# A change to a kernel

A Trainium2 kernel in Tile. Each change is traced through the code before it is run; then its result is given, and at the end why.

## The inputs

From the reference program:

~~~python
kernel_name = 'mk_gnn_resnorm_d1_gnn_r8_d3ed68'
~~~

The reference program's inputs, by name, type and shape:

~~~text
x: float32 [12500, 256]
src: int32 [212500]
dst: int32 [212500]
L0_gnn_W_gc: float32 [256, 256]
L0_gnn_b_gc: float32 [256]
L0_gnn_W_res: float32 [256, 256]
L0_gnn_b_res: float32 [256]
L0_gnn_Wg: float32 [256, 64]
L0_gnn_bg: float32 [64]
L0_gnn_w1: float32 [64, 256, 512]
L0_gnn_b1: float32 [64, 512]
L0_gnn_w2: float32 [64, 512, 256]
L0_gnn_b2: float32 [64, 256]
L0_gnn_gamma: float32 [256]
L0_gnn_beta: float32 [256]
~~~

## The kernel

This version passes the check below. Parts that the changes do not touch are left out, as marked.

~~~python
import heapq
from contextlib import ExitStack
import concourse.bass as bass
import concourse.tile as tile
from concourse import mybir
from concourse._compat import with_exitstack
F32 = mybir.dt.float32
F16 = mybir.dt.float16
BF16 = mybir.dt.bfloat16
I32 = mybir.dt.int32
U32 = mybir.dt.uint32
AF = mybir.ActivationFunctionType
ALU = mybir.AluOpType
AX = mybir.AxisListType
PSUM = bass.MemoryType.PSUM
DRAM = bass.MemoryType.DRAM
P = 128
N = 12500
D = 256
H = 512
E = 64
# ... lines 22 to 24 left out
NT = (N + P - 1) // P
NP = NT * P
RAG = N - (NT - 1) * P
# ... lines 28 to 32 left out
GR = 12
HG = 14
HC = HG * GR
HE = HC * P
# ... lines 37 to 39 left out
UG = HG + NL
MC = UG * GR
# ... lines 42 to 47 left out
NC = MC + SC
# ... lines 49 to 56 left out
NPW = 2 * NP // PW
# ... lines 58 to 60 left out
NOWHERE = 2 * NP
# ... lines 62 to 64 left out
H_STEP = (GR * P * N << 5) // M
L_STEP = (L * N << 5) // M
S_STEP = (SE * N << 5) // M
L_FROM = [(HE + b * BE) * N // M for b in range(NB)]
S_FROM = [(HE + b * BE + BL * L) * N // M for b in range(NB - 1)]
# ... lines 70 to 74 left out
        return L_FROM[b] + ((L_STEP * i) >> 5)
    b, i = divmod(g - UG, SB)
    return S_FROM[b] + ((S_STEP * i) >> 5)
def first_node(g):
    return min(max(center(g) - SL, 0), N - W)
def last_node(g):
    return min(center(g) + SL, N - W)
TD = max((last_node(g + 1) + W - 1) // P - first_node(g) // P + 1 for g in range(0, NG, 2))
TU = 16
TOKENS = [
    64, 62, 56, 45, 45, 44, 42, 41, 40, 40, 38, 38, 38, 37, 37, 36,
    35, 34, 33, 32, 31, 30, 30, 29, 28, 27, 26, 26, 25, 25, 24, 24,
# ... lines 87 to 93 stand in the diff
OUTSIDE = 1000000.0
GROUPS = [(t, 7) for t in range(0, 91, 7)] + [(91, 6)]
D2 = D + 2
LOADS = [(t, 8) for t in range(0, 96, 8)] + [(96, 1), (97, 1)]
DL = D + E
@with_exitstack
def gnn_moe_kernel(
    ctx: ExitStack,
    tc: tile.TileContext,
    x: bass.AP,
    src: bass.AP,
    dst: bass.AP,
    w_gc: bass.AP,
    w_res: bass.AP,
    b_gc: bass.AP,
    b_res: bass.AP,
    wg: bass.AP,
    bg: bass.AP,
    wpack: bass.AP,
    b2: bass.AP,
    gamma: bass.AP,
    beta: bass.AP,
    out: bass.AP,
):
    nc = tc.nc
    V, S, T, GP = nc.vector, nc.scalar, nc.tensor, nc.gpsimd
    DVE, SP = mybir.EngineType.DVE, mybir.EngineType.SP
    dram = ctx.enter_context(tc.tile_pool(name="dram", bufs=1, space=DRAM))
    const = ctx.enter_context(tc.tile_pool(name="const", bufs=1))
    h_d = dram.tile([N, D], F32, name="h_d")
    x2_d = dram.tile([N, D2], F32, name="x2_d")
    acc_d = dram.tile([1 + NPW, P, PW], F32, name="acc_d")
    early_d = dram.tile([NC2, P, 2, D], F32, name="early_d")
    z_d = dram.tile([NP + 4 * 2 * P, D], F32, name="z_d")
    def rows(t):
        return P if t < NT - 1 else RAG
    def whole(ap):
        return ap[: (NT - 1) * P].rearrange("(t p) d -> p t d", p=P)
    def part_of(ap, t0, n):
        if t0 < NT - 1:
            return whole(ap)[:, t0 : t0 + n]
        return ap[t0 * P : N].rearrange("(t p) d -> p t d", t=1)
    diff = const.tile([P, P], I32)
    GP.iota(diff, pattern=[[1, P]], base=0, channel_multiplier=-1)
    ident = const.tile([P, P], F32)
    V.tensor_scalar(ident, diff, 0.0, None, op0=ALU.is_equal)
    before = const.tile([P, P], BF16)
    V.tensor_scalar(before, diff, 0.0, None, op0=ALU.is_gt)
    below = const.tile([P, E], F32)
    V.tensor_scalar(below, diff[:, :E], 0.0, None, op0=ALU.is_lt)
# ... lines 144 to 147 left out
    lane_b = const.tile([P, P], BF16)
    GP.iota(
        lane_b, pattern=[[1, P]], base=0, channel_multiplier=0,
# ... lines 151 to 154 left out
    slots = const.tile([P, NSLOT], F16)
    GP.iota(
        slots, pattern=[[1, NSLOT]], base=0, channel_multiplier=0,
# ... lines 158 to 165 left out
    V.scalar_tensor_tensor(steps, ident, 0.5, steps, op0=ALU.mult, op1=ALU.add)
# ... lines 167 to 170 left out
    r_in = const.tile([P, NT], F32)
    deg_in = const.tile([P, NT + TD], F32)
    V.memset(deg_in, 0.0)
    def rsqrt(pool, o, d, tag=""):
        shape = [d.shape[0], d.shape[1]]
# ... lines 176 to 193 left out
    route = ctx.enter_context(tc.tile_pool(name="route", bufs=1))
# ... lines 195 to 197 left out
    snd = route.tile([P, NSLOT], BF16)
    slot, sorted_ = tables[:, 0], tables[:, 1]
    accp = ctx.enter_context(tc.tile_pool(name="acc", bufs=1))
    acc = accp.tile([P, 2 * NP], F32)
# ... lines 202 to 204 left out
    edge = edge_stack.enter_context(tc.tile_pool(name="edge", bufs=1))
    wcat = edge.tile([P, 4, DL], F32)
    bias = edge.tile([P, DL], F32)
    src_col = edge.tile([P, NC], I32)
    rel = edge.tile([P, NC], F32)
# ... lines 210 to 222 left out
    line = line_stack.enter_context(tc.tile_pool(name="line", bufs=1))
# ... lines 224 to 227 left out
    def early_row(c):
# ... lines 229 to 239 left out
        if c % 2:
            early["wait"].append((c, t))
    def stored():
        c, t = early["wait"].pop(0)
# ... lines 244 to 252 left out
    with ExitStack() as stack:
        one = stack.enter_context(tc.tile_pool(name="e_one", bufs=1))
        two = stack.enter_context(tc.tile_pool(name="e_two", bufs=2))
        ps1 = stack.enter_context(tc.tile_pool(name="e_ps1", bufs=1, space=PSUM))
        ps2 = stack.enter_context(tc.tile_pool(name="e_ps2", bufs=2, space=PSUM))
        hot_stack = stack.enter_context(ExitStack())
        sp = hot_stack.enter_context(tc.tile_pool(name="d_one", bufs=1))
        hp = hot_stack.enter_context(tc.tile_pool(name="d_hot", bufs=2))
# ... lines 261 to 298 left out
        last = HC - P
# ... lines 300 to 308 left out
        def columns(g):
# ... lines 310 to 527 left out
        T.matmul(deg, steps, s_sb, start=False, stop=True)
# ... lines 529 to 599 left out
    def squeeze(bit, a, n, q):
        by = 1 << bit
        lo = max(a, by)
# ... lines 603 to 614 left out
    with ExitStack() as stack:
        two = stack.enter_context(tc.tile_pool(name="h_two", bufs=2))
        ps2 = stack.enter_context(tc.tile_pool(name="h_ps2", bufs=2, space=PSUM))
# ... lines 618 to 621 left out
        held = []
# ... lines 623 to 637 left out
        for i, (t0, n) in enumerate(pieces):
            r = rows(t0)
            xt = xs[:r, t0 : t0 + n]
# ... lines 641 to 657 left out
        V.tensor_reduce(bad_s, bad, axis=AX.X, op=ALU.add)
# ... lines 659 to 669 left out
        with tc.If(unfit > 0):
            V.memset(acc, 0.0)
            def everywhere(e, n):
# ... lines 673 to 683 left out
                GP.indirect_dma_start(
# ... lines 685 to 687 left out
                    in_offset=bass.IndirectOffsetOnAxis(ap=s_c[:, :1], axis=0),
                )
                with tc.For_i(0, NT, 1) as t:
                    o_c = two.tile([P, P], F32, name="o_c")
                    V.tensor_scalar(o_c, lane, d_c, None, op0=ALU.is_equal)
                    V.tensor_scalar_add(d_c, d_c, float(-P))
                    p_c = ps2.tile([P, 4, P], F32, name="p_c")
                    for h in range(2):
                        T.matmul(
                            p_c[:, h], r_c[:, h * P : (h + 1) * P], o_c, start=True, stop=True
                        )
                    T.matmul(p_c[:, 2, 0:1], o_c, ones_f[:, 0:1], start=True, stop=True)
                    m = acc2[:, :, bass.ds(t * P, P)]
                    V.tensor_add(m, p_c[:, 0:2], m)
                    m = deg_in[:, bass.ds(t, 1)]
# ... lines 703 to 706 left out
            V.memset(rel[:, :HC], -1.0)
            V.memset(rel[:, MC:], -1.0)
            V.memset(fits[:, 0:1], 0.0)
            V.memset(fits[:, 1:2], -1.0)
            nc.sync.dma_start(
                acc_d[1:].rearrange("a p f -> p a f"), acc.rearrange("p (a f) -> p a f", f=PW)
            )
    line_stack.close()
    with ExitStack() as stack:
        ps3 = stack.enter_context(tc.tile_pool(name="s_ps3", bufs=2, space=PSUM))
        ps2 = stack.enter_context(tc.tile_pool(name="s_ps2", bufs=2, space=PSUM))
        ps1 = stack.enter_context(tc.tile_pool(name="s_ps1", bufs=1, space=PSUM))
        inner = stack.enter_context(ExitStack())
        one = inner.enter_context(tc.tile_pool(name="s_one", bufs=1))
        hp = inner.enter_context(tc.tile_pool(name="s_hot", bufs=5))
        two = inner.enter_context(tc.tile_pool(name="s_two", bufs=2))
        RR = 4
        ring = []
        for i in range(5):
            r = one.tile([P, RR, D2], F32, name=f"ring{i}")
            V.memset(r[:, :, D : D + 1], 1.0)
            V.memset(r[:, :, D + 1 :], 0.0)
            ring.append(r)
        again_ = []
        for i in range(2):
            r = one.tile([P, 2, D2], F32, name=f"again{i}")
            V.memset(r[:, :, D : D + 1], 1.0)
            V.memset(r[:, :, D + 1 :], 0.0)
            again_.append(r)
        factor = one.tile([P, SC], F32)
        spare = tables.rearrange("p a b c -> p (a b c)").bitcast(F32)
# ... lines 738 to 745 stand in the diff
            return min(LAG, max(1, (MC - 10 - t) // 12))
        def later(t, f, k=1):
            lag = lag_at(t)
            heapq.heappush(todo, (t + k * lag, len(given_at), f))
            given_at.append(t)
        given_at = []
        queue = {"gp": [], "pp": []}
        def take(name, t, f):
            queue[name].append(f)
            if len(queue[name]) == 1:
                later(t, f)
        def give(name, t):
            queue[name].pop(0)
            if queue[name]:
                later(t, queue[name][0])
# ... lines 761 to 766 left out
        laid_to = [HC]
        OR = 4
        turning, to_turn = [0], []
        def hold(t, f):
            to_turn.append(f)
            next_turn(t)
        def next_turn(t):
            while to_turn and turning[0] < 2:
                turning[0] += 1
                to_turn.pop(0)(t)
        def free_turn(t):
            turning[0] -= 1
            next_turn(t)
        o_of, o_last, row_last = {}, {}, {}
        p_of, s_of = {}, {}
        def one_hot(c):
            assert c < laid_to[0]
            u, j = divmod(c, OR)
            if j == 0:
                o_of[u] = hp.tile([P, OR, W], F32, name="o")
            o_last[u] = V.tensor_scalar(
                o_of[u][:, j], lane, rel[:, c : c + 1], None, op0=ALU.is_equal
            )
        def row(c):
# ... lines 791 to 793 left out
            i = GP.indirect_dma_start(
# ... lines 795 to 797 left out
                in_offset=bass.IndirectOffsetOnAxis(ap=src_col[:, c : c + 1], axis=0),
# ... lines 799 to 852 left out
        def numbers(g, s, t):
# ... lines 854 to 860 left out
            for i in range(2):
                V.tensor_scalar(
                    shift[:, i], lane, low[:, g - 1 + i : g + i], None, op0=ALU.is_equal
# ... lines 864 to 867 left out
            V.tensor_tensor(
                e, til[:, :, g - 1 : g + 1].rearrange("p i g -> p g i"),
                num.to_broadcast([P, 2, TD]), op=ALU.mult,
            )
            later(t, lambda t: hold(t, lambda t: turn(g, s, (shift, e), t)))
        def turn(g, s, deg, t):
            q = ps2.tile([P, 4 * P], F32, name="q")
            for h in range(2):
                T.transpose(q[:, h * P : (h + 1) * P], s[:, g % 2, h * P : (h + 1) * P], ident)
            if deg:
                shift, e = deg
                for i in range(2):
                    T.matmul(
                        q[:, 2 * P : 2 * P + TD], shift[:, i], e[:, i], start=i == 0, stop=i == 1
                    )
            later(t, lambda t: to_nodes(g, q, t))
        begins = {}
        begun = [0]
        added = {"main": 0, "again": UG}
        started = [-100]
        def to_nodes(g, q, t):
            which = "main" if g < UG else "again"
            if g % 4 == 0 or which not in begins:
                n = min(4 - g % 4, (UG if g < UG else NG) - g)
                _, r = nc.values_load_multi_w_load_instructions(
# ... lines 893 to 895 left out
                    max_val=N - W,
                    skip_runtime_bounds_check_because="n0_row is clamped where it is made",
                )
                begins[which] = g, r
            n0 = nc.s_assert_within(
                begins[which][1][g - begins[which][0]], first_node(g), last_node(g),
                skip_runtime_bounds_check_because="n0_row is clamped where it is made",
            )
            m = acc2[:, :, bass.ds(n0, W)]
            V.tensor_add(m, q[:, : 2 * P].rearrange("p (h n) -> p h n", h=2), m)
            if g % 2 == 0:
                free_turn(t)
                return
            k = first_node(g - 1) // P
            V.tensor_add(deg_in[:, k : k + TD], q[:, 2 * P : 2 * P + TD], deg_in[:, k : k + TD])
            free_turn(t)
            added[which] = g + 1
            ready = NT
            if added["main"] < UG:
                ready = first_node(added["main"]) // P
# ... lines 916 to 950 stand in the diff
            def scales(t):
                a = v["rsq_r"][:, :n]
                V.reciprocal(a, a)
                b = of("rsq_q", [P, 2])[:, :n]
                V.tensor_mul(b, a, a)
# ... lines 956 to 979 stand in the diff
                of("i8", [P, 2, 8], U32)
# ... lines 981 to 1054 stand in the diff
                    junk = of("junk", [P, E])
                    for k in range(2):
                        V.scalar_tensor_tensor(
                            junk[:r], lane[:r, :E], v["ix"][:r, i, k : k + 1], ahead[:r],
                            op0=ALU.is_equal, op1=ALU.mult, accum_out=v["rk"][:r, i, k : k + 1],
                        )
                give("pp", t)
                codes(t)
# ... lines 1063 to 1088 stand in the diff
                )
                lo = v["lo"][:r, i, k : k + 1]
                vals = two.tile([P, 2, P], BF16, name="vals", bufs=4)
                V.tensor_scalar(
                    vals[:r, 0], lane_b[:r], lo, float(P * (1 + t0 + i + k * NT)),
                    op0=ALU.is_equal, op1=ALU.mult,
                )
                V.tensor_scalar(
                    vals[:r, 1], lane_b[:r], lo, part[:r], op0=ALU.is_equal, op1=ALU.mult
# ... lines 1098 to 1110 stand in the diff
        def squeeze_all():
            steps_of = []
            for i in range(1, BITS):
                for a in range(0, L, 4 * P):
                    n = min(4 * P, L - a)
                    steps_of += squeeze(i, a, n, scratch[:NL, :n])
            for a in range(0, GR * P, 4 * P):
                v = slice(a, a + 4 * P)
                for k, to in enumerate(l_out):
                    q = scratch[:NL]
                    steps_of += [
                        lambda v=v, q=q, k=k: V.tensor_scalar(
                            q, l_w[:, v], 9, (1 << 14) - 1,
                            op0=ALU.arith_shift_right, op1=ALU.bitwise_and,
# ... lines 1125 to 1127 left out
                        lambda v=v, q=q, to=to: S.copy(to[:, v], q),
                    ]
            return steps_of
        def lay(j, which, t):
            squeezed[0] = True
            v = l_out[which]
            q = ps2.tile([P, 4 * P], F32, name="q").rearrange("p (a b) -> p a b", b=P)
            for i in range(4):
                T.transpose(
                    q[:, i, :NL], v[:, (j + i) * P : (j + i + 1) * P], ident[:NL, :NL]
                )
            at_row(t + 4, lambda t: laid(j, which, q, t))
        def laid(j, which, q, t):
            to = by_group((src_col, rel)[which][:, HC:MC])[:, :, j : j + 4].rearrange("p g a -> p a g")
            if which == 0:
                S.activation(to, q[:, :, :NL], AF.Copy, scale=fits[:, 0:1])
                free_turn(t)
            else:
                S.activation(
                    to, q[:, :, :NL], AF.Identity, scale=fits[:, 0:1], bias=fits[:, 1:2]
                )
                free_turn(t)
                if j == GR - 4:
                    for i in range(0, NL * GR, 4 * P):
                        at_row(t + 4 + i // P, lambda t, i=i: marks(i))
        def marks(i):
            c = HC + i
            n = min(4 * P, MC - c)
            laid_to[0] = c + n
            V.tensor_single_scalar(
                mark[:, i : i + n], rel[:, c : c + n], MARK - 0.5, op=ALU.is_gt
            )
            V.scalar_tensor_tensor(
                rel[:, c : c + n], mark[:, i : i + n], float(-MARK), rel[:, c : c + n],
                op0=ALU.mult, op1=ALU.add,
            )
        def at_row(c, f):
            heapq.heappush(todo, (c, len(given_at), f))
            given_at.append(c)
# ... lines 1167 to 1213 left out
        def look_up(k, wide, t):
# ... lines 1215 to 1220 left out
            at_row(t + 2, lambda t: factors(k, wide, p_r, t))
        def factors(k, wide, p_r, t):
            for i in range(2):
                c = 2 * k + i
                V.scalar_tensor_tensor(
                    wide[:, i * P : i * P + NT], lane[:, :NT], high[:, c : c + 1], p_r[:, i],
                    op0=ALU.is_equal, op1=ALU.mult, accum_out=factor[:, c : c + 1],
                )
            free_turn(t)
            for i in range(2):
                c = 2 * k + i
                V.tensor_scalar(
                    wide[:, i * P : (i + 1) * P], lane, rel[:, MC + c : MC + c + 1], None,
                    op0=ALU.is_equal,
                )
            at_row(t + 2, lambda t: scaled(k, wide, t))
        def scaled(k, wide, t):
            r = again_[k % 2]
            for i in range(2):
                c = 2 * k + i
                S.activation(r[:, i, :D], r[:, i, :D], AF.Copy, scale=factor[:, c : c + 1])
            at_row(t + 2, lambda t: sum_again(k, 0, wide, t))
        def sum_again(k, i, wide, t):
            g, j = divmod(2 * k + i, SR)
            T.matmul(
                p_again, wide[:, i * P : (i + 1) * P], again_[k % 2][:, i],
                start=j == 0, stop=j == SR - 1,
            )
            if j == SR - 1:
                at_row(t + 2, lambda t: out_of(UG + g, t))
            if i == 1 and k + 2 < NC2:
                at_row(max(t + 1, fetch_at[k + 2]), lambda t: fetch_again(k + 2, t))
            if i == 0:
                if j == SR - 1:
                    at_row(t + 4, lambda t: sum_again(k, 1, wide, t))
# ... lines 1256 to 1259 left out
        }):
            AHEAD = 12
            fetch(0)
            cleared([0, NPW // 2])
            for i in range(1, NPW // 2):
                at_row(20 + 20 * i, lambda t, i=i: cleared(
                    [j for j in (i, NPW // 2 + i) if j < NPW - 4]
                ))
            at_row(40, lambda t: nc.sync.dma_start(z_d[N:NP], acc_d[0][: NP - N, :D]))
            for i in range(2):
                at_row(50 + 10 * i, lambda t, i=i: nc.sync.dma_start(
                    z_d[NP + i * 4 * P : NP + (i + 1) * 4 * P].rearrange(
                        "(p r) d -> p (r d)", r=4
# ... lines 1273 to 1278 stand in the diff
            for c in range(MC):
                row(c)
                if c + AHEAD < MC:
                    one_hot(c + AHEAD)
                while todo and todo[0][0] <= c:
                    heapq.heappop(todo)[2](c)
            while todo:
# ... lines 1286 to 1304 stand in the diff
    over_n = route.tile([1, 1], I32)
    with ExitStack() as stack:
        one = stack.enter_context(tc.tile_pool(name="b_one", bufs=1))
        ps1 = stack.enter_context(tc.tile_pool(name="b_ps1", bufs=1, space=PSUM))
        junk = one.tile([E, E], F32)
        cnt = one.tile([E, 1], F32)
        V.scalar_tensor_tensor(
            junk, total[:E], 1.0, ident[:E, :E], op0=ALU.mult, op1=ALU.mult, accum_out=cnt
        )
        pos = one.tile([E, 2], F32)
        V.tensor_scalar(
            junk, total[:E], cnt, None, op0=ALU.is_gt, op1=ALU.add, accum_out=pos[:, 0:1]
        )
        V.scalar_tensor_tensor(
            junk, total[:E], cnt, below[:E], op0=ALU.is_equal, op1=ALU.mult,
# ... lines 1320 to 1322 left out
        perm = one.tile([E, E], F32)
        V.tensor_scalar(perm, lane[:E, :E], pos[:, 0:1], None, op0=ALU.is_equal)
        V.tensor_copy(pos[:, 0:1], part[:E])
        V.tensor_scalar_min(pos[:, 1:2], cnt, float(CAP))
        ord_p = ps1.tile([1, 2, E], F32)
        for k in range(2):
            T.matmul(ord_p[:, k], pos[:, k : k + 1], perm, start=True, stop=True)
        V.tensor_copy(exp_row, ord_p[:, 0])
        V.tensor_scalar_mul(exp8_row, ord_p[:, 0], float(RPE))
        V.tensor_copy(total[0:1], ord_p[:, 1])
    with ExitStack() as stack:
        wp = stack.enter_context(tc.tile_pool(name="w", bufs=3))
        one = stack.enter_context(tc.tile_pool(name="x_one", bufs=1))
        two = stack.enter_context(tc.tile_pool(name="x_two", bufs=2))
        ps1 = stack.enter_context(tc.tile_pool(name="x_ps1", bufs=1, space=PSUM))
        ps2 = stack.enter_context(tc.tile_pool(name="x_ps2", bufs=2, space=PSUM))
        REGS = 4
        def load(e):
            w = wp.tile([P, WROW], F32, name="w")
            nc.sync.dma_start(w, wpack[bass.ds(e, 1)].rearrange("a p f -> p (a f)"))
            bb = wp.tile([P, D], F32, name="bb")
            nc.sync.dma_start(bb, b2[bass.ds(e, 1)].to_broadcast([P, D]))
            return w, bb
        def overfull():
            room = one.tile([1, E], F32)
            at = 0
            for b in sorted(set(TOKENS), reverse=True):
                V.memset(room[:, at : at + TOKENS.count(b)], float(b * TU))
                at += TOKENS.count(b)
            V.tensor_tensor(room, total[0:1], room, op=ALU.is_gt)
            some = one.tile([1, 1], F32)
            V.tensor_reduce(some, room, axis=AX.X, op=ALU.add)
            V.tensor_copy(over_n, some)
        def gather(at, m):
            xg = []
            for k in range(0, m, P):
                r = min(P, m - k)
                k //= P
                g = two.tile([P, D2], F32, name="xg", bufs=16)
                GP.indirect_dma_start(
                    out=g[:r],
                    out_offset=None,
                    in_=x2_d,
                    in_offset=bass.IndirectOffsetOnAxis(ap=at[:r, 0, k : k + 1], axis=0),
                )
                xg.append(g[:r])
            return xg
        def turn(xg):
            xtp = ps1.tile([P, 2, 4 * P], F32, name="xtp")
            for k, g in enumerate(xg):
                r = g.shape[0]
                for c in range(2):
                    T.transpose(
                        xtp[:, c, k * P : k * P + r], g[:, c * P : (c + 1) * P], ident[:r, :r]
                    )
            m = k * P + r
            xT = two.tile([P, 2, 4 * P], F32, name="xT")
            V.tensor_copy(xT[:, :, :m], xtp[:, :, :m])
            return xT
        def hidden(w, xT, m):
            w1 = w[:, : 2 * H].rearrange("p (c h) -> p c h", h=H)
            h1 = two.tile([P, 4, 4 * P], F32, name="h1")
            for j in range(4):
                hp = ps2.tile([P, 4 * P], F32, name="hp", bufs=4)
                for c in range(2):
                    T.matmul(
                        hp[:, :m], w1[:, c, j * P : (j + 1) * P], xT[:, c, :m],
                        start=c == 0, stop=c == 1,
                    )
                S.activation(
                    h1[:, j, :m], hp[:, :m], AF.Gelu,
                    bias=w[:, 2 * H + 4 * D + j : 2 * H + 4 * D + j + 1],
                )
            return h1
        def gates_of(xg, second):
            gate = two.tile([P, 4], F32, name="gate", bufs=4)
            for k, g in enumerate(xg):
                r = g.shape[0]
                V.scalar_tensor_tensor(
                    gate[:r, k : k + 1], second[:r, k : k + 1], g[:, D + 1 :], g[:, D : D + 1],
                    op0=ALU.mult, op1=ALU.add,
                )
# ... lines 1405 to 1427 stand in the diff
                st = GP.indirect_dma_start(
                    out=z_d,
                    out_offset=bass.IndirectOffsetOnAxis(
                        ap=at[:r, 1, k : k + 1], axis=0
                    ),
                    in_=yo[:r],
                    in_offset=None,
                    compute_op=ALU.add,
                )
# ... lines 1437 to 1456 stand in the diff
            for j in range(k):
                m = (n - b + k - j - 1) // (k - j)
                parts.append((i, b, min(m * P, TOKENS[i] * TU - b * P)))
                b += m
        AHEAD = 3
        xg, given = {}, {}
# ... lines 1463 to 1478 stand in the diff
                        skip_runtime_bounds_check_because="exp8_row is an order of the experts",
# ... lines 1480 to 1495 stand in the diff
        def turned(q):
            i, b, m = parts[q]
            gate[q] = gates_of(xg[q], snd_sorted[:, i * RPE + b : i * RPE + b + 4])
            return turn(xg.pop(q))
        gate = {}
        snd_sorted = one.tile([P, NSLOT], F32)
# ... lines 1502 to 1507 stand in the diff
                    t0, n = LOADS[(q - 6) // 4]
                    r = rows(t0)
                    nc.sync.dma_start(xs[:r, t0 : t0 + n], part_of(x, t0, n))
                h1 = hidden(given[i][0], xT, m)
                if q + AHEAD < len(parts):
                    begin(q + AHEAD)
                if q + 1 < len(parts):
                    xT = turned(q + 1)
                outputs(*given[i], table(q), gate.pop(q), h1, m, f"expert{i}")
                if q == 16:
                    overfull()
        with tc.If(nc.values_load(over_n[0:1, 0:1]) > 0):
            for a in range(NT):
                r = rows(a)
                again = two.tile([P, D], F32, name="yo", bufs=6)
                nc.sync.dma_start(again[:r], x2_d[a * P : a * P + r, :D])
                nc.sync.dma_start(z_d[a * P : a * P + r], again[:r])
            with tc.For_i(0, E, 1) as e:
                w, bb = load(e)
                at = two.tile([P, 2, RPE], I32, name="at")
                V.tensor_copy(at, slot[:, :, bass.ds(e * RPE, RPE)])
                second = two.tile([P, RPE], F32, name="second")
                V.tensor_copy(second, snd[:, bass.ds(e * RPE, RPE)])
                for b in range(0, RPE, 4):
                    ab = at[:, :, b : b + 4]
                    g = gather(ab, 4 * P)
                    gb = gates_of(g, second[:, b : b + 4])
                    outputs(w, bb, ab, gb, hidden(w, turn(g), 4 * P), 4 * P, None)
    with ExitStack() as stack:
        one = stack.enter_context(tc.tile_pool(name="f_one", bufs=1))
        two = stack.enter_context(tc.tile_pool(name="f_two", bufs=2))
        zq = stack.enter_context(tc.tile_pool(name="f_z", bufs=1))
        ps1 = stack.enter_context(tc.tile_pool(name="f_ps1", bufs=1, space=PSUM))
        ps2 = stack.enter_context(tc.tile_pool(name="f_ps2", bufs=5, space=PSUM))
# ... lines 1542 to 1546 left out
        z3 = z_d[:NP].rearrange("(t p) d -> p t d", p=P)
# ... lines 1548 to 1552 left out
        S.activation(stat[:, 0, 0, 0:1], ones_f[:, 0:1], AF.Sqrt)
        def feature(t, h, n=1):
            u, i = divmod(t, 8)
            if t == NT - 1:
                u, i = u + 1, 0
            return homes[u][:, i : i + n, h * P : (h + 1) * P]
        for t0, n in [(0, 4), (4, 4)] + LOADS[1:]:
            r = rows(t0)
            u, i = (t0 // 8, t0 % 8) if t0 < NT - 1 else (len(homes) - 1, 0)
# ... lines 1562 to 1564 left out
            for b in range(0, n, 4) if t0 < NT - 2 else [-1]:
                for h in range(2):
                    q = ps2.tile([P, 4, P], F32, name="q")
                    at = 0
# ... lines 1569 to 1602 left out
        base = one.tile([P, 2], F32)
# ... lines 1604 to 1610 left out
        for g, units in enumerate(sets):
# ... lines 1612 to 1614 left out
            at = 0
            for u in units:
# ... lines 1617 to 1625 left out
                for i in range(0, n, 2):
                    k = min(2, n - i)
                    q = ps2.tile([P, 4, P], F32, name="q")
                    for j in range(k):
                        t = t0 + i + j
                        for h in range(2):
                            to, y = q[:r, 2 * j + h], feature(t, h)[:, 0, :r]
# ... lines 1633 to 1658 left out
            at = 0
            for u in units:
# ... lines 1661 to 1663 left out
                for i in range(n):
                    S.activation(
                        z[:, i], z[:, i], AF.Identity,
                        bias=m[:r, at : at + 1], scale=rs[:r, at : at + 1],
# ... lines 1668 to 1672 left out
def kernel(**inputs):
# ... lines 1674 to 1678 left out
    w2 = a["w2"].reshape(E, 4, P, D).transpose(0, 2, 1, 3).reshape(E, P, 4 * D)
    b1 = a["b1"].reshape(E, 4, P).transpose(0, 2, 1)
    given = {
# ... lines 1682 to 1708 left out
~~~

## The check

Each version is built for the chip and then run in the instruction-level simulator with its race detector on. The run must end, and the outputs must be finite and agree with the reference within bounds. A version can fail by a data race, a semaphore race, a deadlock, NaN or inf, wrong values, a read of memory that it has not written, or a refusal by the build. The simulator fills memory that was never written with NaN and refuses most reads of bytes that still belong to an earlier tile. Tile gives a tile its slot at its first write; tiles of one tag take their slots in the order in which the code first writes them, while other ready work may be reordered; a deadlock over slots is found when the kernel is built. The race detector takes semaphore waits and drains, with what follows from them, as order. Queue order serves between TensorE's matmuls and transposes, except in the row-tile case below; on another engine it does not order a compute instruction's write after an earlier compute instruction's read, whatever the distance. It also counts as data races, when nothing orders them, two engines on one PSUM bank and 32-partition quadrant, reads included; two matmuls from different row tiles of one tiling mode into one bank and quadrant; and two Pool instructions in which different Q7 cores both read or both write the same 16 partitions, the cores being counted from each operand's start partition. A wait on an engine's compute instruction covers its earlier compute instructions. Most reads of SBUF or PSUM bytes last written under another tensor's name are refused, padding included.

## Change 1, to the kernel above

~~~diff
--- before.py
+++ after.py
@@ -87,7 +87,6 @@
     24, 24, 23, 22, 22, 22, 21, 21, 21, 21, 20, 20, 19, 19, 19, 18,
     18, 18, 17, 16, 16, 16, 15, 15, 14, 14, 13, 13, 13, 13, 12, 11,
 ]
-TURN = 96
 RPE = CAP // P
 NSLOT = E * RPE
 WROW = 2 * H + 4 * D + 4
@@ -738,8 +737,19 @@
         tab = ps1.tile([P, NSLOT], F32, name="tab")
         banks = [ps1.tile([P, 4 * P], F32, name=f"bank{i}") for i in range(2)]
         gps = [b[:, :DL] for b in banks]
-        p_again = ps1.tile([P, D2], F32, name="p_again")
+        banks.append(ps1.tile([P, 4 * P], F32, name="bank2"))
+        p_again = banks[2][:, :D2]
+        gps.append(banks[2][:, :DL])
         pps = [b[:, DL : DL + 2 * E].rearrange("p (k e) -> p k e", e=E) for b in banks]
+        END = NT - 3
+        y_end = rel[:, HC : HC + 3 * DL].rearrange("p (i c) -> p i c", i=3)
+        spots = {"at": HC}
+        def spot(n, dt=F32):
+            a = spots["at"]
+            k = n // 2 if dt == BF16 else n
+            spots["at"] = a + k
+            v = src_col[:, a : a + k]
+            return v if dt == I32 else v.bitcast(dt)
         LAG = 11
         todo = []
         def lag_at(t):
@@ -916,35 +926,48 @@
             if added["again"] < NG:
                 ready = min(ready, first_node(added["again"]) // P)
             while begun[0] < NT:
-                n = 2 if begun[0] < NT - 2 else 1
+                n = 1 if begun[0] == 0 else 2 if begun[0] < END else 3
                 if begun[0] + n > ready:
                     break
                 at = max(t, started[0] + max(6, 2 * lag_at(t) + 2))
                 started[0] = at
-                if at > t:
+                if n < 3 and at > t:
                     at_row(at, lambda t, t0=begun[0], n=n: nodes(t0, n, t))
                 else:
                     nodes(begun[0], n, t)
                 begun[0] += n
         xts = {}
         def fetch(t0):
-            if t0 >= NT:
+            if t0 >= END:
                 return
-            n, r = (2, P) if t0 < NT - 2 else (1, rows(t0))
+            n = 2 if t0 else 1
             xts[t0] = two.tile([P, 2, D], F32, name="xt", bufs=3)
-            S.dma_start(xts[t0][:r, :n], x[t0 * P : t0 * P + (n - 1) * P + r].rearrange(
-                "(t p) d -> p t d", p=r))
+            S.dma_start(xts[t0][:, :n], x[t0 * P : (t0 + n) * P].rearrange("(t p) d -> p t d", p=P))
         def nodes(t0, n, t):
-            r = rows(t0)
-            fetch(t0 + n)
-            xt = xts.pop(t0)
+            last = n == 3
+            at_row(t + 12, lambda t: fetch(t0 + n))
             v = {}
-            d_in = two.tile([P, 2], F32, name="d_in")
-            d_in = d_in[:, :n]
+            def of(name, shape, dt=F32, bufs=None):
+                if last and shape[1] == 2:
+                    m = 1
+                    for k in shape[2:]:
+                        m *= k
+                    o = spot(3 * m, dt)
+                    if len(shape) == 3:
+                        o = o.rearrange("p (a b) -> p a b", a=3)
+                else:
+                    o = two.tile(shape, dt, name=name, bufs=bufs)
+                v[name] = o
+                return o
+            d_in = of("d_in", [P, 2])[:, :n]
             V.tensor_scalar_max(d_in, deg_in[:, t0 : t0 + n], 1.0)
-            def of(name, shape, dt=F32, bufs=None):
-                v[name] = two.tile(shape, dt, name=name, bufs=bufs)
-                return v[name]
+            def by_rows(to, of):
+                k = n if not last else 2
+                nc.sync.dma_start(
+                    to[t0 * P : (t0 + k) * P].rearrange("(t p) d -> p t d", p=P), of[:, :k]
+                )
+                if last:
+                    nc.sync.dma_start(to[(t0 + k) * P : N], of[:RAG, k])
             def square_root(t):
                 S.activation(of("rsq_r", [P, 2])[:, :n], d_in, AF.Sqrt)
                 later(t, scales)
@@ -956,24 +979,25 @@
                 V.tensor_mul(b, b, d_in)
                 V.tensor_scalar(b, b, -0.5, 1.5, op0=ALU.mult, op1=ALU.add)
                 V.tensor_mul(r_in[:, t0 : t0 + n], a, b)
+                if last:
+                    both_done(t)
+                    return
                 V.tensor_mul(of("root", [P, 2])[:, :n], d_in, r_in[:, t0 : t0 + n])
                 later(t, scale)
             def scale(t):
                 for i in range(n):
-                    S.activation(xt[:r, i], xt[:r, i], AF.Copy, scale=v["root"][:r, i : i + 1])
+                    S.activation(xt[:, i], xt[:, i], AF.Copy, scale=v["root"][:, i : i + 1])
                 later(t, lambda t: hold(t, turn_x))
             def turn_x(t):
                 v["q"] = ps2.tile([P, 4 * P], F32, name="q")
                 q = v["q"].rearrange("p (i k n) -> p i k n", i=2, k=2)
                 for i in range(n):
                     for k in range(2):
-                        T.transpose(
-                            q[:, i, k, :r], xt[:r, i, k * P : (k + 1) * P], ident[:r, :r]
-                        )
+                        T.transpose(q[:, i, k], xt[:, i, k * P : (k + 1) * P], ident)
                 later(t, turned)
             def turned(t):
                 q = v.pop("q").rearrange("p (i k n) -> p i k n", i=2, k=2)
-                S.copy(of("xT", [P, 2, 2, P])[:, :n, :, :r], q[:, :n, :, :r])
+                S.copy(of("xT", [P, 2, 2, P])[:, :n], q[:, :n])
                 free_turn(t)
                 of("y", [P, 2, DL])
                 of("top", [P, 2, 8])
@@ -981,74 +1005,80 @@
                 take("gp", t, dense)
             def dense(t):
                 for i in range(n):
-                    a = (t0 + i) * P
+                    a, r = (t0 + i) * P, rows(t0 + i)
                     for k in range(2):
                         T.matmul(
                             gps[i][:r], acc2[:, k, a : a + r], wcat[:, k],
-                            start=k == 0, stop=False,
+                            start=k == 0, stop=last and k == 1,
                         )
-                    for k in range(2):
+                    for k in range(0 if last else 2):
                         T.matmul(
                             gps[i][:r], v["xT"][:, i, k, :r], wcat[:, 2 + k],
                             start=False, stop=k == 1,
                         )
-                later(t, best)
+                if last:
+                    both_done(t)
+                else:
+                    later(t, best)
+            def both_done(t):
+                v["done"] = v.get("done", 0) + 1
+                if v["done"] == 2:
+                    later(t, best)
             def best(t):
                 y, top, i8 = v["y"], v["top"], v["i8"]
                 for i in range(n):
+                    r = rows(t0 + i)
                     V.scalar_tensor_tensor(
-                        y[:r, i], gps[i][:r], r_in[:r, t0 + i : t0 + i + 1], bias[:r],
-                        op0=ALU.mult, op1=ALU.add,
+                        y[:r, i], gps[i][:r], r_in[:r, t0 + i : t0 + i + 1],
+                        y[:r, i] if last else bias[:r], op0=ALU.mult, op1=ALU.add,
                     )
                 give("gp", t)
                 for i in range(n):
+                    r = rows(t0 + i)
                     V.max(top[:r, i], y[:r, i, D:])
                 for i in range(n):
+                    r = rows(t0 + i)
                     V.max_index(i8[:r, i], top[:r, i], y[:r, i, D:])
-                nc.sync.dma_start(
-                    z_d[t0 * P : t0 * P + (n - 1) * P + r].rearrange("(t p) d -> p t d", p=r),
-                    y[:r, :n, :D],
-                )
-                V.tensor_sub(of("less", [P, 2])[:r, :n], top[:r, :n, 1], top[:r, :n, 0])
+                by_rows(z_d, y[:, :, :D])
+                V.tensor_sub(of("less", [P, 2])[:, :n], top[:, :n, 1], top[:, :n, 0])
                 later(t, exponential)
                 ix = of("ix", [P, 2, 2])
-                V.tensor_copy(ix[:r, :n], i8[:r, :n, 0:2])
+                V.tensor_copy(ix[:, :n], i8[:, :n, 0:2])
                 o1 = of("o1", [P, 2, E], BF16)
                 both = of("both", [P, 2, E], BF16)
                 for j in range(n):
                     V.tensor_scalar(
-                        o1[:r, j], lane_b[:r, :E], ix[:r, j, 0:1], None, op0=ALU.is_equal
+                        o1[:, j], lane_b[:, :E], ix[:, j, 0:1], None, op0=ALU.is_equal
                     )
                     V.scalar_tensor_tensor(
-                        both[:r, j], lane_b[:r, :E], ix[:r, j, 1:2], o1[:r, j],
+                        both[:, j], lane_b[:, :E], ix[:, j, 1:2], o1[:, j],
                         op0=ALU.is_equal, op1=ALU.add,
                     )
                 of("rk", [P, 2, 2])
                 take("pp", t, count)
             def exponential(t):
-                S.activation(v["less"][:r, :n], v["less"][:r, :n], AF.Exp)
+                S.activation(v["less"][:, :n], v["less"][:, :n], AF.Exp)
                 later(t, gates)
             def gates(t):
-                e, y = v["less"][:r, :n], v["y"]
-                p = of("gate", [P, 2])[:r, :n]
+                e, y = v["less"][:, :n], v["y"]
+                p = of("gate", [P, 2])[:, :n]
                 V.tensor_scalar_add(p, e, 1.0)
                 V.reciprocal(p, p)
-                V.tensor_copy(y[:r, :n, D], p)
+                V.tensor_copy(y[:, :n, D], p)
                 V.scalar_tensor_tensor(
-                    y[:r, :n, D + 1], e, -1.0, p, op0=ALU.add, op1=ALU.mult
-                )
-                nc.sync.dma_start(
-                    x2_d[t0 * P : t0 * P + (n - 1) * P + r].rearrange("(t p) d -> p t d", p=r),
-                    y[:r, :n, :D2],
-                )
+                    y[:, :n, D + 1], e, -1.0, p, op0=ALU.add, op1=ALU.mult
+                )
+                by_rows(x2_d, y[:, :, :D2])
             def count(t):
                 both = v["both"]
                 for i in range(n):
+                    r = rows(t0 + i)
                     T.matmul(pps[i][:r, 0], before[:r, :r], both[:r, i], start=True, stop=True)
                     T.matmul(pps[i][:, 1], ones_b[:r], both[:r, i], start=True, stop=True)
                 later(t, ranks)
             def ranks(t):
                 for i in range(n):
+                    r = rows(t0 + i)
                     ahead = of("ahead", [P, E])
                     V.tensor_add(ahead[:r], pps[i][:r, 0], total[:r])
                     V.tensor_add(total, pps[i][:, 1], total)
@@ -1063,26 +1093,27 @@
             def codes(t):
                 rk, ix = v["rk"], v["ix"]
                 rk_i = of("rk_i", [P, 2, 2], I32)
-                V.tensor_copy(rk_i[:r, :n], rk[:r, :n])
-                V.tensor_single_scalar(rk_i[:r, :n], rk_i[:r, :n], 7, op=ALU.arith_shift_right)
+                V.tensor_copy(rk_i[:, :n], rk[:, :n])
+                V.tensor_single_scalar(rk_i[:, :n], rk_i[:, :n], 7, op=ALU.arith_shift_right)
                 blk = of("blk", [P, 2, 2])
-                V.tensor_copy(blk[:r, :n], rk_i[:r, :n])
+                V.tensor_copy(blk[:, :n], rk_i[:, :n])
                 V.scalar_tensor_tensor(
-                    of("lo", [P, 2, 2])[:r, :n], blk[:r, :n], float(-P), rk[:r, :n],
+                    of("lo", [P, 2, 2])[:, :n], blk[:, :n], float(-P), rk[:, :n],
                     op0=ALU.mult, op1=ALU.add,
                 )
                 code = of("code", [P, 2, 2])
                 V.tensor_scalar(
-                    code[:r, :n], blk[:r, :n], float(RPE), OUTSIDE, op0=ALU.is_ge, op1=ALU.mult
-                )
-                V.tensor_add(code[:r, :n], code[:r, :n], blk[:r, :n])
+                    code[:, :n], blk[:, :n], float(RPE), OUTSIDE, op0=ALU.is_ge, op1=ALU.mult
+                )
+                V.tensor_add(code[:, :n], code[:, :n], blk[:, :n])
                 V.scalar_tensor_tensor(
-                    code[:r, :n], ix[:r, :n], float(RPE), code[:r, :n], op0=ALU.mult, op1=ALU.add
+                    code[:, :n], ix[:, :n], float(RPE), code[:, :n], op0=ALU.mult, op1=ALU.add
                 )
                 for i in range(n):
                     for k in range(2):
                         later(t, lambda t, i=i, k=k: entries(i, k, t), (2 * i + k) / 2)
             def entries(i, k, t):
+                r = rows(t0 + i)
                 at = two.tile([P, NSLOT], BF16, name="at", bufs=4)
                 V.tensor_scalar(
                     at[:r], slots[:r], v["code"][:r, i, k : k + 1], None, op0=ALU.is_equal
@@ -1098,13 +1129,48 @@
                 )
                 later(t, lambda t: enter(i, k, at, vals, t))
             def enter(i, k, at, vals, t):
+                r = rows(t0 + i)
+                entered[0] += 1
                 for m in range(2):
                     assert squeezed[0]
                     T.matmul(
                         tab, vals[:r, m], at[:r],
-                        start=t0 + i + k + m == 0, stop=t0 + i == NT - 1 and k + m == 2,
+                        start=entered[0] + m == 1, stop=entered[0] + m == 2 * NT + 1,
                     )
+            if last:
+                v["y"] = y_end
+                of("top", [P, 2, 8])
+                of("i8", [P, 2, 8], U32)
+                take("gp", t, dense)
+            else:
+                xt = xts.pop(t0)
             later(t, square_root)
+        entered = [0]
+        def x_part(i, t):
+            a, r = (END + i) * P, rows(END + i)
+            xt = two.tile([P, D], F32, name="x_end", bufs=1)
+            S.dma_start(xt[:r], x[a : a + r])
+            def turn_x(t):
+                q = ps2.tile([P, 4 * P], F32, name="q")
+                q = q[:, : 2 * P].rearrange("p (k n) -> p k n", k=2)
+                for k in range(2):
+                    T.transpose(q[:, k, :r], xt[:r, k * P : (k + 1) * P], ident[:r, :r])
+                later(t, lambda t: turned(q, t))
+            def turned(q, t):
+                xT = two.tile([P, 2, 2, P], F32, name="xT")
+                S.copy(xT[:, 0, :, :r], q[:, :, :r])
+                free_turn(t)
+                take("gp", t, lambda t: product(xT, t))
+            def product(xT, t):
+                for k in range(2):
+                    T.matmul(
+                        gps[0][:r], xT[:, 0, k, :r], wcat[:, 2 + k], start=k == 0, stop=k == 1
+                    )
+                later(t, base)
+            def base(t):
+                V.tensor_add(y_end[:r, i], gps[0][:r], bias[:r])
+                give("gp", t)
+            at_row(t + 8, lambda t: hold(t, turn_x))
         scratch = tab.bitcast(I32)
         l_out = [late[:NL, k * GR * P : (k + 1) * GR * P] for k in range(2)]
         squeezed = [False]
@@ -1273,6 +1339,8 @@
                     ),
                     acc_d[0][:, : 4 * D],
                 ))
+            for i in range(3):
+                at_row(MC - 180 + 30 * i, lambda t, i=i: x_part(i, t))
             compact_by(HC - AHEAD)
             for c in range(AHEAD):
                 one_hot(c)
@@ -1286,19 +1354,13 @@
                 t, _, f = heapq.heappop(todo)
                 f(t)
         inner.close()
-        one = stack.enter_context(tc.tile_pool(name="s_end", bufs=1))
-        spread = one.tile([P, NSLOT], I32)
+        assert entered[0] == 2 * NT and len(xts) == 0
+        dead = acc[:, NP + 62 * P : NP + 74 * P].rearrange("p (k n) -> p k n", k=3)
+        node, free, spread = dead[:, 0], dead[:, 1], dead[:, 2].bitcast(I32)
         GP.iota(spread, pattern=[[0, E], [P, RPE]], base=N, channel_multiplier=1)
-        second = one.tile([P, NSLOT], F32)
-        V.tensor_single_scalar(second, tab, P * (NT + 1) - 0.5, op=ALU.is_gt)
-        node = one.tile([P, NSLOT], F32)
-        V.scalar_tensor_tensor(node, second, float(-NP), tab, op0=ALU.mult, op1=ALU.add)
+        V.tensor_single_scalar(snd, tab, P * (NT + 1) - 0.5, op=ALU.is_gt)
+        V.scalar_tensor_tensor(node, snd, float(-NP), tab, op0=ALU.mult, op1=ALU.add)
         V.tensor_scalar(slot[:, 0], node, float(-P), 0.0, op0=ALU.add, op1=ALU.max)
-        V.tensor_copy(snd, second)
-        free = one.tile([P, NSLOT], F32)
-        V.tensor_single_scalar(free, tab, 0.0, op=ALU.is_equal)
-        V.tensor_tensor(free, free, spread, op=ALU.mult)
-        V.tensor_tensor(slot[:, 1], free, slot[:, 0], op=ALU.add)
     edge_stack.close()
     exp_row = route.tile([1, E], I32)
     exp8_row = route.tile([1, E], I32)
@@ -1405,23 +1467,14 @@
             return gate
         def outputs(w, bb, at, gate, h1, m, group):
             w2 = w[:, 2 * H : 2 * H + 4 * D].rearrange("p (c d) -> p c d", d=D)
-            n = -(-m // P)
-            a = (n - 1) * P
-            turned_last = m - a <= TURN
-            if turned_last:
-                yt = turned_outputs(w2, h1[:, :, a:m], m - a)
-            for k in range(n):
+            for k in range(-(-m // P)):
                 r = min(P, m - k * P)
                 yp = ps2.tile([P, D], F32, name="yp")
-                if turned_last and k == n - 1:
-                    for c in range(2):
-                        T.transpose(yp[:r, c * P : (c + 1) * P], yt[:, c, :r], ident)
-                else:
-                    for j in range(4):
-                        T.matmul(
-                            yp[:r], h1[:, j, k * P : k * P + r], w2[:, j],
-                            start=j == 0, stop=j == 3,
-                        )
+                for j in range(4):
+                    T.matmul(
+                        yp[:r], h1[:, j, k * P : k * P + r], w2[:, j],
+                        start=j == 0, stop=j == 3,
+                    )
                 yo = two.tile([P, D], F32, name="yo", bufs=6)
                 V.tensor_add(yo[:r], yp[:r], bb[:r])
                 V.tensor_scalar_mul(yo[:r], yo[:r], gate[:r, k : k + 1])
@@ -1437,20 +1490,8 @@
                 if group:
                     tc.declare_no_dep(st.ins, group=group, reason="no node has an expert twice")
                     tc.add_to_no_dep_group(group, st.ins)
-        def turned_outputs(w2, h1, r):
-            ytp = ps2.tile([P, 4 * P], F32, name="hp", bufs=4)
-            ytp = ytp[:, : 2 * P].rearrange("p (c r) -> p c r", c=2)
-            for c in range(2):
-                for j in range(4):
-                    T.matmul(
-                        ytp[:, c, :r], w2[:, j, c * P : (c + 1) * P], h1[:, j],
-                        start=j == 0, stop=j == 3,
-                    )
-            yt = two.tile([P, 2, P], F32, name="yt")
-            S.copy(yt[:, :, :r], ytp[:, :, :r])
-            return yt
         parts = []
-        for i in range(E):
+        for i in [E - 1, *range(E - 1)]:
             n = -(-TOKENS[i] * TU // P)
             k = -(-n // 4)
             b = 0
@@ -1463,16 +1504,18 @@
         def begin(q):
             i, b, m = parts[q]
             if b == 0:
-                if i % REGS == 0:
+                k = 0 if i == E - 1 else i % REGS
+                if k == 0:
+                    n = 1 if i == E - 1 else min(REGS, E - 1 - i)
                     _, regs = nc.values_load_multi_w_load_instructions(
-                        exp_row[0:1, i : i + REGS],
+                        exp_row[0:1, i : i + n],
                         engines=[SP],
                         min_val=0,
                         max_val=E - 1,
                         skip_runtime_bounds_check_because="exp_row is an order of the experts",
                     )
                     _, columns = nc.values_load_multi_w_load_instructions(
-                        exp8_row[0:1, i : i + REGS],
+                        exp8_row[0:1, i : i + n],
                         engines=[DVE],
                         min_val=0,
                         max_val=(E - 1) * RPE,
@@ -1480,16 +1523,19 @@
                     )
                     given["regs"] = regs, columns
                 regs, columns = given["regs"]
-                V.tensor_copy(
-                    sorted_[:, :, i * RPE : (i + 1) * RPE],
-                    slot[:, :, bass.ds(columns[i % REGS], RPE)],
-                )
-                V.tensor_copy(
-                    snd_sorted[:, i * RPE : (i + 1) * RPE],
-                    snd[:, bass.ds(columns[i % REGS], RPE)],
-                )
-                given[i] = load(regs[i % REGS])
+                columns_of[i] = columns[k]
+                sort_slots(i, 0)
+                if q >= AHEAD:
+                    sort_slots(i, 1)
+                given[i] = load(regs[k])
             xg[q] = gather(table(q), m)
+        columns_of = {}
+        def sort_slots(i, which):
+            to = slice(i * RPE, (i + 1) * RPE)
+            of = bass.ds(columns_of[i], RPE)
+            V.tensor_copy(sorted_[:, which, to], slot[:, which, of])
+            if which:
+                V.tensor_copy(snd_sorted[:, to], snd[:, of])
         def table(q):
             i, b, m = parts[q]
             return sorted_[:, :, i * RPE + b : i * RPE + b + 4]
@@ -1502,6 +1548,10 @@
         with tc.manual_schedule(engines={mybir.EngineType.PE}):
             for q in range(AHEAD):
                 begin(q)
+            V.scalar_tensor_tensor(free, node, 0.0, spread, op0=ALU.is_equal, op1=ALU.mult)
+            V.tensor_tensor(slot[:, 1], free, slot[:, 0], op=ALU.add)
+            for i in sorted({parts[q][0] for q in range(AHEAD)}):
+                sort_slots(i, 1)
             xT = turned(0)
             for q, (i, b, m) in enumerate(parts):
                 if q >= 6 and q % 4 == 2 and (q - 6) // 4 < len(LOADS):
~~~

### Trace

1. The hunks, in order.
 - `TURN` is dropped.
 - `p_again` moves from its own PSUM tile into `bank2`. `gps` and `pps` grow to three entries, and `END`, `y_end` (columns of `rel`) and `spot` (columns of `src_col`) appear.
 - Node groups become 1, then 2s, then 3. `fetch` is delayed to `t + 12`.
 - `of`, `by_rows`, `both_done` and the per-tile `r` reshape the node chain. `enter` counts calls with `entered`.
 - `x_part` computes the residual product of the last three tiles early.
 - The `s_end` pool goes; `node`, `free` and `spread` move into `acc`.
 - The turned output path goes. Expert 63 runs first, and `sort_slots` splits the table copies around the late `slot[:, 1]` write.

2. Group arithmetic. N = 12500 gives NT = 98, NP = 12544, RAG = 84 and END = 95. `begun` goes 0, 1, 3, ..., 93, 95: 1 + 2·47 = 95, then n = 3 reaches 98. No tile is skipped. `fetch(95)` returns because 95 >= END, which suits the last group, as it pops no `xt`.

3. PSUM count. Before: `tab`, two banks, `p_again`. After: `tab`, three banks. 320 + 128 = 448 columns fit 512. Can `gps[2]` overwrite `p_again` while it is summing? The n = 3 group needs `ready` = 98, so neither `added["main"] < UG` nor `added["again"] < NG` may hold. Every again sum has then been transposed and added. The Trainium skill says `first_mm` clears the bits of a whole bank and quadrant; no sum is open in that bank then. Closed.

4. Flags in `dense`. The last group issues k = 0 with start and k = 1 with `stop=last and k == 1`. `product` is a complete pair on `gps[0]`. Each runs consecutively on TensorE, and the `gp` queue lets one owner in until `give`. The count matmuls are single start/stop pairs, so they leave no sum open. Closed.

5. Flags on `tab`. `entered` is 1 at the first call: 1 + 0 == 1 starts. The second matmul has 2. The 196th call has 196 and 197, and 2·98 + 1 = 197 stops. The start matmul comes from tile 0 with 128 rows, and covers all 512 columns. Tile 0 starts alone, hence earlier. Might it meet `assert squeezed[0]`? Group 1 ends near row 24. At least two more lags of 11 precede `to_nodes`, and about ten lags lead to `enter`: 24 + 22 + 110 = 156 at the least. `one_hot(168)` is called at c = 156 and needs `laid_to` above 168, so the lays precede that by several rows. Closed, by a modest margin.

6. Arithmetic of the last group. The old sum was (acc·w + root·x·w_res)·r_in + bias, with root·r_in = 1. The new one has `base` write x·w_res + bias, and `best` forms gps·r_in + y in place. These agree. `both_done` waits for both the `r_in` write and `dense`. The three `x_part` calls begin at rows MC-180, MC-150 and MC-120, and each takes about 8 + 4 lags, so `base` comes before the final group joins the FIFO.

7. Who owns `y_end`? It is `rel[:, 168:1128]`. A group has 12·128 = 1536 edges within a 128-node window, so MC should exceed 1128 clearly; M itself is left out. At row MC-120 or later the one-hots have passed those columns. `marks` had already rewritten them. The write follows the reads in program order on a tracked tensor, so Tile adds what is needed.

8. `spot` sizes: d_in, rsq_r, rsq_q, less and gate are 3 each, top and i8 24 each; ix, rk, rk_i, blk, lo and code 6 each; o1 and both 192 bf16 = 96 words each. That is 15 + 48 + 36 + 192 = 291 columns from 168, and it fits. All of `row(c)` for c < MC has been issued, since the last group waits for the last main group. `bitcast` keeps the tensor's name.

9. Rows 84..127 of the third tile. `top`, `i8` and `rk` are written only on `[:r]`, while `less`, `ix` and `codes` read all 128 rows. Is that unwritten memory? Those bytes hold node ids from `laid`, written on all partitions under the name `src_col`. As F32 the ids, non-negative and at most 14 bits, are tiny subnormals; `Exp` gives about 1. Nothing is NaN. `by_rows` stores only `of[:RAG, k]`, and matmuls take `[:r]`. Closed.

10. `fetch` at `t + 12`. The next `nodes` comes no sooner than `max(6, 2 * lag_at(t) + 2)` rows later: 24 at lag 11, but under 12 once the lag is 4 or less, from about row MC-70. `xts.pop(t0)` would then meet a missing key. Natural spacing: main groups move about 96 nodes per 12 rows, so a two-tile group becomes ready about every 32 rows, and `added` updates every 24. Shrinking lags compress this, to perhaps 16 rows. The closing jump to `ready = NT` can release tile 93 close behind 91. The deciding constants are left out; this stays a possible build-time failure, not a shown one.

11. `x_end` has one buffer. Its next DMA is issued 30 rows after the previous one, and the transposes 8 rows after their DMA plus any `hold`. With two turns of about a lag each, a delay beyond 22 rows is unlikely. The slot is then released in time. The pool grows by 1 KiB; the total cannot be formed.

12. `dead` is `acc` columns 20480 to 22016, three pieces of 512. The dense reads of those nodes precede it in program order, on a tracked tensor. `tab` codes: a second choice is at least 128·99 = 12672, and minus 12544 leaves 128, so `node` is 0 exactly where `tab` is 0. `snd` holds 0 or 1 in bf16, exact. Only `tab` is a PSUM input in each instruction, as the Trainium skill demands of VectorE. The Pool iota writes SBUF. If `xs` is a view of `acc` with 256 columns a tile, tiles 80 to 86 are loaded from q = 46, long after `free` is read.

13. Expert order. Part 0 is expert 63 with 176 tokens, parts 1 and 2 are expert 0's halves. `begin` loads `exp_row[63:64]`, then `[0:4]`, and finally `min(4, 63 - 60)` = 3. For q < 3 only plane 0 is copied; `gather` reads only `at[:r, 0]`. Then `slot[:, 1]` is written and experts 0 and 63 get plane 1 and `snd_sorted` before `turned(0)` reads them and before the first scatter. Later parts copy both at once. The If branch reads complete `slot` and `snd`.

14. Weighing. The riskiest new access is the full-height read of `top` and `rk` in reused `src_col`; it closes because `laid` wrote every partition there with small non-negative ids. The one open place is the 12-row fetch against shrinking spacing, which would be met at build. Nothing printed makes that certain, and the natural spacing speaks against it. The forecast is a pass.

Verdict before the run: it passes the check (chance of passing: 73 in 100).

### Result

The version deadlocked.

~~~text
DeadlockException: Deadlock detected!
Tile xT_19061 (needed by I-19062, InstTensorCopy from kernel.py::1000) is waiting for a slot of tag 'xT' (without tag= or offset=, a tile's tag is its name) of pool 's_two' (bufs=2); all of that tag's slots are held by xT_18790, xT_18938.
Tile o_19176 (needed by I-19177, InstTensorScalarPtr from kernel.py::797) is waiting for a slot of tag 'o' (without tag= or offset=, a tile's tag is its name) of pool 's_hot' (bufs=5); all of that tag's slots are held by o_18923, o_18976, o_19035, o_19082, o_19141.
If the tiles on a line above must be live at the same time, raise bufs= for their tag or give some of them another tag.
  line 1755, in kernel: with tile.TileContext(nc) as tc:
~~~

## Trying a fix

The message's first line names tag `xT`: the copy at line 1000, the node chain's `S.copy(of("xT", ...))`, wants a slot while xT_18790 and xT_18938 hold both. The second line, tag `o`, likely follows, because TensorE stalls before its one-hot reads. An `xT` is freed by `dense` or `product`, which wait in the `gp` queue. One owner keeps that queue for two lags, 22 rows at lag 11. Node groups may start every 24 rows, and the `x_part` line with `30 * i` adds an owner every 30 rows: demand exceeds service, so a third `xT` is written in the code before the first one's reader. A repair must take the parts out of the `xT` ring and bound the queue. Copying back into `x_end` costs no space; starting each part after the previous `base` leaves at most one part queued.

~~~diff
--- before.py
+++ after.py
@@ -1158,6 +1158,6 @@
                 later(t, lambda t: turned(q, t))
             def turned(q, t):
-                xT = two.tile([P, 2, 2, P], F32, name="xT")
-                S.copy(xT[:, 0, :, :r], q[:, :, :r])
+                xT = xt.rearrange("p (k n) -> p k n", k=2)
+                S.copy(xT[:, :, :r], q[:, :, :r])
                 free_turn(t)
                 take("gp", t, lambda t: product(xT, t))
@@ -1165,5 +1165,5 @@
                 for k in range(2):
                     T.matmul(
-                        gps[0][:r], xT[:, 0, k, :r], wcat[:, 2 + k], start=k == 0, stop=k == 1
+                        gps[0][:r], xT[:, k, :r], wcat[:, 2 + k], start=k == 0, stop=k == 1
                     )
                 later(t, base)
@@ -1171,4 +1171,6 @@
                 V.tensor_add(y_end[:r, i], gps[0][:r], bias[:r])
                 give("gp", t)
+                if i < 2:
+                    at_row(t + 20, lambda t: x_part(i + 1, t))
             at_row(t + 8, lambda t: hold(t, turn_x))
         scratch = tab.bitcast(I32)
@@ -1340,6 +1342,5 @@
                     acc_d[0][:, : 4 * D],
                 ))
-            for i in range(3):
-                at_row(MC - 180 + 30 * i, lambda t, i=i: x_part(i, t))
+            at_row(MC - 280, lambda t: x_part(0, t))
             compact_by(HC - AHEAD)
             for c in range(AHEAD):
~~~

Only node groups now use `xT`, and one part delays them by at most about 22 rows, so a third group should find the first one's `dense` already issued. `x_end` is reused only after its `product`. No space is added. The chain takes roughly 65 to 85 rows a part and likely ends before the last group. The risks are the start at MC - 280 against hidden constants, and a fault in the end group that the deadlock hid. Chance of passing: 66 in 100.

The patched version passed the check.

The build now finishes and the check passes, which bears out that the parts' use of `xT` and `gp` led to the deadlock; leaving the `xT` ring, chaining the parts and starting them earlier were not tested apart, and the patched version was not run on a chip. "A repair must" do both was too strong: the message also offers more `bufs` for the tag, which was not tried. It cures the fault, giving up only the overlap between parts and the later start. "65 to 85 rows a part" is high at the low end: without waits, 8 + 3·11 + 20 = 61. The start at `MC - 280` rested on left-out constants.

## Why change 1 failed

The deciding rule, from the check and the message: a tile waits at its first write for a slot of its tag. Where TensorE keeps the order of the code, the matmuls that free the oldest `xT` must not stand behind TensorE work that itself waits for the copy that needs a third. The line that would fix TensorE's order in this phase is left out; the deadlock suggests that order, but no printed line shows it.

Before the change only the node groups wrote `xT`. They start at least `2 * lag_at(t) + 2` rows apart, and one holds `gp` for two lags, so the queue kept up.

On a chip. The build stops while the instructions are being ordered, so no program exists and nothing reaches a chip.

The trace in hindsight. Step 6 fell short: its conclusion that `base` comes before the final group joins the FIFO is not contradicted, but "about 8 + 4 lags" was weighed only against that group, not against the other parts and groups in the queue. The printed chain is 8 rows plus three lags (`turned`, `product`, `base`), 41 rows at lag 11, before any wait for `hold` or `gp`; that, like the step's own 52 rows, exceeds the 30-row spacing, so the parts overlap.

Step 4 closed on "the `gp` queue lets one owner in until `give`", which settles the bank but not what the waiters hold. Step 11 counted the slots of `x_end`, and no step counted those of `xT`, though `xT = two.tile([P, 2, 2, P], F32, name="xT")` stands in the new code beside the old `of("xT", [P, 2, 2, P])`.

Step 10's doubt concerned `at_row(t + 12, lambda t: fetch(t0 + n))`. The patched version leaves that line alone and passed, so no such failure occurred. Step 14 was false in calling that fetch "the one open place": the slots of `xT` were open too, and they are what failed.

To carry over. When a change adds a second producer to a serial queue, and each entry writes a tile of a shared tag before it queues, compare the queue's service time with the combined arrival rate and count the tiles its waiters hold against `bufs`.
